# Reworked tail of the expert sum: the last two down projections written token-major onto an already transposed partial sum, with new bank, semaphore and copy order for the output

A Trainium2 kernel in raw Bass, reviewed for correctness before it was run.

## The reference

~~~python
import numpy as np
import jax
import jax.numpy as jnp
def _softmax(x, axis=-1):
    return jax.nn.softmax(x, axis=axis)
def _gelu(x):
    return jax.nn.gelu(x, approximate=True)
def _silu(x):
    return jax.nn.silu(x)
def _sigmoid(x):
    return jax.nn.sigmoid(x)
def _layernorm(x, axis=-1, eps=1e-05):
    m = jnp.mean(x, axis=axis, keepdims=True)
    v = jnp.var(x, axis=axis, keepdims=True)
    return (x - m) / jnp.sqrt(v + eps)
def _scatter_add(tgt, idx, src, axis=0):
    return tgt.at[idx].add(src)
def _segment_sum(src, seg, n):
    return jax.ops.segment_sum(src, seg, n)
kernel_name = 'mk_xattn_ffn_d1_seqx_r8_850fe9'
def setup_inputs(seed: int=0):
    np.random.seed(seed)
    _w = jnp.asarray
    def _rec_inputs():
        import jax
        import jax.numpy as jnp
        _rk = jax.random.key(seed)
        x = 7.22e-05 + 1 * jax.random.normal(jax.random.fold_in(_rk, 1), (32, 64, 128), jnp.float32)
        _lenS = 64 - jax.random.randint(jax.random.fold_in(_rk, 7), (32,), 0, max(1, 64 // 4) + 1, jnp.int32)
        _lenS2 = 64 - jax.random.randint(jax.random.fold_in(_rk, 8), (32,), 0, max(1, 64 // 4) + 1, jnp.int32)
        _ctx_1024P = jax.random.normal(jax.random.fold_in(_rk, 11), (32, 16, 128), jnp.float32)
        _ctx_1024c = jax.random.dirichlet(jax.random.fold_in(_rk, 511), 0.3 * jnp.ones((16,), jnp.float32), (32, 64))
        _ctx_1024t = jnp.einsum('bsk,bkd->bsd', _ctx_1024c, _ctx_1024P)
        _ctx_1024t = _ctx_1024t * jax.lax.rsqrt(jnp.mean(jnp.square(_ctx_1024t)) + 1e-12) * 0.953939
        ctx_1024 = 4.13588e-05 + 0.999923 * (_ctx_1024t + 0.3 * jax.random.normal(jax.random.fold_in(_rk, 611), (32, 64, 128), jnp.float32))
        _validS = jnp.arange(64)[None, :] < _lenS[:, None]
        _validS2 = jnp.arange(64)[None, :] < _lenS2[:, None]
        _causal = jnp.tril(jnp.ones((64, 64), dtype=bool))
        mask_BxS2_ff1 = jnp.where(jnp.ones((32, 64), dtype=bool), 1.0, 0.0).astype(jnp.float32)
        return (x, ctx_1024, mask_BxS2_ff1)
    x, ctx_1024, mask_BxS2_ff1 = _rec_inputs()
    def _L0_xattn_setup():
        import jax, jax.numpy as jnp
        import numpy as np
        B, S, D = (4, 256, 128)
        H, DK, DV, DFF = (8, 128, 128, 256)
        MASK_VALUE = -1e+30
        EPS = 1e-14
        def _layernorm(x, g, b):
            mean = jnp.mean(x, axis=-1, keepdims=True)
            var = jnp.mean(jnp.square(x - mean), axis=-1, keepdims=True)
            return (x - mean) / jnp.sqrt(var + EPS) * g + b
        key = jax.random.key(seed)
        ks = jax.random.split(key, 10)
        def g(k, shape, scale=0.02):
            return jax.random.normal(k, shape, dtype=jnp.float32) * scale
        return {'query': jax.random.normal(ks[0], (B, S, D), dtype=jnp.float32), 'key': jax.random.normal(ks[1], (B, S, D), dtype=jnp.float32), 'value': jax.random.normal(ks[2], (B, S, D), dtype=jnp.float32), 'mask': jnp.ones((B, S), dtype=jnp.float32), 'Wq': g(ks[3], (H, D, DK)), 'Wk': g(ks[4], (H, D, DK)), 'Wv': g(ks[5], (H, D, DV)), 'Wo': g(ks[6], (H * DV, D)), 'W1': g(ks[7], (D, DFF)), 'b1': jnp.zeros((DFF,), dtype=jnp.float32), 'W2': g(ks[8], (DFF, D)), 'b2': jnp.zeros((D,), dtype=jnp.float32), 'gamma': jnp.ones((2,), dtype=jnp.float32), 'beta': jnp.zeros((2,), dtype=jnp.float32)}
    _L0_xattn_all = _L0_xattn_setup()
    _L0_xattn_in = {k: v for k, v in _L0_xattn_all.items() if k in ('Wq', 'Wk', 'Wv', 'Wo', 'W1', 'b1', 'W2', 'b2', 'gamma', 'beta')}
    del _L0_xattn_all
    def _L0_ffn_setup():
        import jax, jax.numpy as jnp
        import numpy as np
        B, S, D = (1, 256, 128)
        E, F = (16, 128)
        NG, TKG, K = (4, 2, 4)
        NSH = 2
        SCALE = 2.5
        STD = 0.02
        EPG = E // NG
        def _route(x_flat, router_w, bias):
            logits = x_flat.astype(jnp.float32) @ router_w.T
            scores = jax.nn.sigmoid(logits)
            s = scores + bias[None, :]
            sg = s.reshape(-1, NG, EPG)
            group_score = jax.lax.top_k(sg, 2)[0].sum(-1)
            gidx = jax.lax.top_k(group_score, TKG)[1]
            gmask = jnp.sum(jax.nn.one_hot(gidx, NG, dtype=jnp.float32), axis=1) > 0
            emask = jnp.repeat(gmask, EPG, axis=1)
            masked = jnp.where(emask, s, -1.0)
            topk_idx = jax.lax.top_k(masked, K)[1]
            tw = jnp.take_along_axis(scores, topk_idx, axis=1)
            tw = tw / (tw.sum(-1, keepdims=True) + 1e-20)
            tw = tw * SCALE
            return (topk_idx, tw)
        key = jax.random.key(seed)
        ks = jax.random.split(key, 8)
        return {'hidden_states': jax.random.normal(ks[0], (B, S, D), jnp.float32), 'router_w': jax.random.normal(ks[1], (E, D), jnp.float32) * STD, 'bias': jnp.zeros((E,), jnp.float32), 'gate_w': jax.random.normal(ks[2], (E, D, F), jnp.float32) * STD, 'up_w': jax.random.normal(ks[3], (E, D, F), jnp.float32) * STD, 'down_w': jax.random.normal(ks[4], (E, F, D), jnp.float32) * STD, 'sh_gate_w': jax.random.normal(ks[5], (D, NSH * F), jnp.float32) * STD, 'sh_up_w': jax.random.normal(ks[6], (D, NSH * F), jnp.float32) * STD, 'sh_down_w': jax.random.normal(ks[7], (NSH * F, D), jnp.float32) * STD}
    _L0_ffn_all = _L0_ffn_setup()
    _L0_ffn_in = {k: v for k, v in _L0_ffn_all.items() if k in ('router_w', 'bias', 'gate_w', 'up_w', 'down_w', 'sh_gate_w', 'sh_up_w', 'sh_down_w')}
    del _L0_ffn_all
    return {'x': x, 'ctx_1024': ctx_1024, 'mask_BxS2_ff1': mask_BxS2_ff1, 'L0_xattn_Wq': _L0_xattn_in['Wq'], 'L0_xattn_Wk': _L0_xattn_in['Wk'], 'L0_xattn_Wv': _L0_xattn_in['Wv'], 'L0_xattn_Wo': _L0_xattn_in['Wo'], 'L0_xattn_W1': _L0_xattn_in['W1'], 'L0_xattn_b1': _L0_xattn_in['b1'], 'L0_xattn_W2': _L0_xattn_in['W2'], 'L0_xattn_b2': _L0_xattn_in['b2'], 'L0_xattn_gamma': _L0_xattn_in['gamma'], 'L0_xattn_beta': _L0_xattn_in['beta'], 'L0_ffn_router_w': _L0_ffn_in['router_w'], 'L0_ffn_bias': _L0_ffn_in['bias'], 'L0_ffn_gate_w': _L0_ffn_in['gate_w'], 'L0_ffn_up_w': _L0_ffn_in['up_w'], 'L0_ffn_down_w': _L0_ffn_in['down_w'], 'L0_ffn_sh_gate_w': _L0_ffn_in['sh_gate_w'], 'L0_ffn_sh_up_w': _L0_ffn_in['sh_up_w'], 'L0_ffn_sh_down_w': _L0_ffn_in['sh_down_w']}
def reference(x, ctx_1024, mask_BxS2_ff1, L0_xattn_Wq, L0_xattn_Wk, L0_xattn_Wv, L0_xattn_Wo, L0_xattn_W1, L0_xattn_b1, L0_xattn_W2, L0_xattn_b2, L0_xattn_gamma, L0_xattn_beta, L0_ffn_router_w, L0_ffn_bias, L0_ffn_gate_w, L0_ffn_up_w, L0_ffn_down_w, L0_ffn_sh_gate_w, L0_ffn_sh_up_w, L0_ffn_sh_down_w):
    import jax
    import jax.numpy as jnp
    def _L0_xattn_ref(query, key, value, mask, Wq, Wk, Wv, Wo, W1, b1, W2, b2, gamma, beta):
        import jax, jax.numpy as jnp
        import numpy as np
        B, S, D = (4, 256, 128)
        H, DK, DV, DFF = (8, 128, 128, 256)
        MASK_VALUE = -1e+30
        EPS = 1e-14
        def _layernorm(x, g, b):
            mean = jnp.mean(x, axis=-1, keepdims=True)
            var = jnp.mean(jnp.square(x - mean), axis=-1, keepdims=True)
            return (x - mean) / jnp.sqrt(var + EPS) * g + b
        q = jnp.einsum('bsd,hdk->bhsk', query, Wq)
        k = jnp.einsum('btd,hdk->bhtk', key, Wk)
        v = jnp.einsum('btd,hdv->bhtv', value, Wv)
        A = jnp.einsum('bhsk,bhtk->bhst', q, k)
        m = mask[:, None, None, :]
        A = m * A + (1.0 - m) * MASK_VALUE
        A = jax.nn.softmax(A, axis=-1)
        o = jnp.einsum('bhst,bhtv->bshv', A, v).reshape(query.shape[0], query.shape[1], -1)
        proj = o @ Wo
        x = _layernorm(value + proj, gamma[0], beta[0])
        ffn = jax.nn.relu(x @ W1 + b1) @ W2 + b2
        x = _layernorm(x + ffn, gamma[1], beta[1])
        return x
    def _L0_ffn_ref(hidden_states, router_w, bias, gate_w, up_w, down_w, sh_gate_w, sh_up_w, sh_down_w):
        import jax, jax.numpy as jnp
        import numpy as np
        B, S, D = (1, 256, 128)
        E, F = (16, 128)
        NG, TKG, K = (4, 2, 4)
        NSH = 2
        SCALE = 2.5
        STD = 0.02
        EPG = E // NG
        def _route(x_flat, router_w, bias):
            logits = x_flat.astype(jnp.float32) @ router_w.T
            scores = jax.nn.sigmoid(logits)
            s = scores + bias[None, :]
            sg = s.reshape(-1, NG, EPG)
            group_score = jax.lax.top_k(sg, 2)[0].sum(-1)
            gidx = jax.lax.top_k(group_score, TKG)[1]
            gmask = jnp.sum(jax.nn.one_hot(gidx, NG, dtype=jnp.float32), axis=1) > 0
            emask = jnp.repeat(gmask, EPG, axis=1)
            masked = jnp.where(emask, s, -1.0)
            topk_idx = jax.lax.top_k(masked, K)[1]
            tw = jnp.take_along_axis(scores, topk_idx, axis=1)
            tw = tw / (tw.sum(-1, keepdims=True) + 1e-20)
            tw = tw * SCALE
            return (topk_idx, tw)
        x = hidden_states.reshape(-1, D)
        topk_idx, tw = _route(x, router_w, bias)
        combine = (jax.nn.one_hot(topk_idx, E, dtype=tw.dtype) * tw[..., None]).sum(1)
        h = jnp.einsum('td,edf->etf', x, gate_w)
        u = jnp.einsum('td,edf->etf', x, up_w)
        y = jnp.einsum('etf,efd->etd', jax.nn.silu(h) * u, down_w)
        routed = jnp.einsum('etd,te->td', y, combine)
        sh = jax.nn.silu(x @ sh_gate_w) * (x @ sh_up_w) @ sh_down_w
        return (routed + sh).reshape(hidden_states.shape)
    x = x + _L0_xattn_ref(_layernorm(x, axis=-1), ctx_1024, ctx_1024, mask_BxS2_ff1, L0_xattn_Wq, L0_xattn_Wk, L0_xattn_Wv, L0_xattn_Wo, L0_xattn_W1, L0_xattn_b1, L0_xattn_W2, L0_xattn_b2, L0_xattn_gamma, L0_xattn_beta)
    x = x + _L0_ffn_ref(_layernorm(x, axis=-1), L0_ffn_router_w, L0_ffn_bias, L0_ffn_gate_w, L0_ffn_up_w, L0_ffn_down_w, L0_ffn_sh_gate_w, L0_ffn_sh_up_w, L0_ffn_sh_down_w)
    return x
_drawn_inputs = setup_inputs
def setup_inputs(seed=0):
    import zlib
    import numpy as np
    out = dict(_drawn_inputs(seed))
    spreads = {'L0_xattn_b1': (0.0, 0.76),
     'L0_xattn_b2': (0.0, 0.1),
     'L0_xattn_gamma': (1.0, 0.2),
     'L0_xattn_beta': (0.0, 0.35),
     'L0_ffn_bias': (0.0, 0.8)}
    factors = {'L0_xattn_Wq': 5.081,
     'L0_xattn_Wk': 5.062,
     'L0_ffn_router_w': 8.0,
     'L0_ffn_gate_w': 8.0,
     'L0_ffn_up_w': 8.0,
     'L0_ffn_down_w': 8.0,
     'L0_ffn_sh_gate_w': 8.0,
     'L0_ffn_sh_up_w': 8.0,
     'L0_ffn_sh_down_w': 8.0}
    for name, (base, spread) in spreads.items():
        noise = np.random.default_rng([zlib.crc32(name.encode()), seed]).standard_normal(out[name].shape)
        drawn = base * np.exp(spread * noise) if base else spread * noise
        out[name] = jnp.asarray(drawn.astype(out[name].dtype))
    for name, factor in factors.items():
        out[name] = (out[name] * factor).astype(out[name].dtype)
    return out
~~~

## The kernel before

This version passed the check below.

Parts that the change does not touch are left out, as marked.

~~~python
from contextlib import ExitStack
import concourse.bass as bass
import concourse.mybir as mybir
import numpy as np
F32 = mybir.dt.float32
F32R = mybir.dt.float32r
ALU = mybir.AluOpType
ACT = mybir.ActivationFunctionType
AX = mybir.AxisListType
P = 128
NB, SEQ = 32, 64
T = NB * SEQ
NT = T // P
CH = 4
TPC = NT // CH
CW = T // CH
BPC = NB // CH
NH = 8
HP = NH // 2
NF = 2
NSH = 2
NE = 16
NX = NSH + NE
NG, EPG = 4, 4
TOPK = 4
MARK, TAKEN = 3.0e38, -3.0e38
ROUTE_SCALE = 2.5
BIG = 1.0e30
EPS_IN, EPS_ATTN = 1e-5, 1e-14
SRING = 3
LAG = 4
SPLIT_FROM = 36
RING = 4
GU = 2 * P
VEC = 4 + P + NE
def build(nc, x, x_cols, ctx_in, mask_tok, mask_pairs, w_attn, w_gu, w_dn, small, w1, w2, vec, out):
    es = ExitStack()
    with es:
        def sb(name, shape, dt=F32):
            return es.enter_context(nc.sbuf_tensor(name, shape, dt))
        def sem(name):
            return es.enter_context(nc.semaphore(name))
        with ExitStack() as soft:
            def early(name, shape):
                return soft.enter_context(nc.sbuf_tensor(name, shape, F32))
# ... lines 46 to 99 left out
        dn_flat = w_flat[:, 0:NX * P]
        dn = dn_flat.rearrange("p (e d) -> p e d", d=P)
        BATCH_E = 6
        stage = w_flat[:, NX * P:NX * P + BATCH_E * GU].rearrange("p (e n) -> p e n", n=GU)
        k_flat = [k[:].rearrange("p b h s -> p (b h s)") for k in k_T]
        o_flat = [o[:].rearrange("p a h d -> p (a h d)") for o in o_T]
        HALF = T // 2
        comb = [k_flat[0][:, i * HALF:(i + 1) * HALF] for i in range(RING)]
        dn_hi = key_room[:, 0:NX * P]
        act = [k_flat[1][:, i * CW:(i + 1) * CW] for i in range(4)]
        silu = [x_T[:, i * CW:(i + 1) * CW] for i in range(2)]
        s_u = [x_T[:, i * CW:(i + 1) * CW] for i in range(2, 4)]
        acc_out = [o_flat[c // 2][:, c % 2 * CW:(c % 2 + 1) * CW] for c in range(CH)]
        comb_dram = nc.dram_tensor("comb_dram", [2, NE, T // 2], F32, kind="Internal").ap()
        BATCH = [(0, NT // 2), (NT // 2, NT // 2)]
# ... lines 115 to 120 left out
        SCRATCH = 172 * (NT // 2)
        class Scratch:
            def __init__(self, b):
                self.n = n = BATCH[b][1]
                room, at = ((k_flat[0], BPC * CW - SCRATCH), (k_flat[1], 4 * CW))[b]
                def take(width):
                    nonlocal at
                    at += n * width
                    return room[:, at - n * width:at].rearrange("p (t e) -> p t e", e=width)
                self.score, self.biased, self.kept_score, self.m_tmp = (take(NE) for _ in range(4))
                self.choice, self.taken = (take(NE + 8 - TOPK) for _ in range(2))
# ... lines 132 to 135 left out
        bank = [es.enter_context(nc.psum_tensor(f"bank{i}", [P, CW], F32)) for i in range(8)]
        o_bank = bank[2:4]
        sc_bank, t_bank, av_bank, post_bank = bank[4], bank[5], bank[6], bank[7]
        acc = [bank[3], bank[6], bank[2], bank[7]]
        key_bank = bank[0:2]
        h_bank, u_bank = bank[0:2], bank[4:6]
        ld_x0, ld_x1, ld_x = sem("ld_x0"), sem("ld_x1"), sem("ld_x")
        ld_xt = [sem(f"ld_xt{i}") for i in range(3)]
# ... lines 144 to 146 left out
        ld_dn, ld_gu = sem("ld_dn"), sem("ld_gu")
        ld_w = [[sem(f"ld_w0{q}") for q in range(HP)], [sem(f"ld_w1{half}") for half in range(2)]]
        const_step, ident_done = sem("const_step"), sem("ident_done")
        mask_done, ctx_m_ready = sem("mask_done"), sem("ctx_m_ready")
# ... lines 151 to 163 left out
        o_full = [sem(f"o_full{i}") for i in range(2)]
        o_taken = [sem(f"o_taken{i}") for i in range(2)]
        sc_full, sc_taken, max_ready = sem("sc_full"), sem("sc_taken"), sem("max_ready")
        sub_ready, exp_ready = sem("sub_ready"), sem("exp_ready")
        sum_ready, rsum_ready = sem("sum_ready"), sem("rsum_ready")
        prob_ready, t_full, prob_T_ready = sem("prob_ready"), sem("t_full"), sem("prob_T_ready")
        av_full, y_ready = sem("av_full"), sem("y_ready")
        post_full, post_free = sem("post_full"), sem("post_free")
        xm_full, mT_lo_ready = sem("xm_full"), sem("mT_lo_ready")
        logits_full, logits_ready = sem("logits_full"), sem("logits_ready")
        x1_b2_ready, x_beta_ready = sem("x1_b2_ready"), sem("x_beta_ready")
        mT_hi_ready, xm_T_ready = sem("mT_hi_ready"), sem("xm_T_ready")
        sigmoid_ready, route_step, route_done = sem("sigmoid_ready"), sem("route_step"), sem("route_done")
        comb_turned, comb_T_ready, comb_stored = sem("comb_turned"), sem("comb_T_ready"), sem("comb_stored")
        comb_loaded = [sem(f"comb_loaded{i}") for i in range(RING)]
        gu_hi_ready, gu_lo_ready = sem("gu_hi_ready"), sem("gu_lo_ready")
        dn_hi_ready, dn_lo_ready = sem("dn_hi_ready"), sem("dn_lo_ready")
        act_hi_ready, act_lo_ready = sem("act_hi_ready"), sem("act_lo_ready")
        h_full, u_full, down_full = sem("h_full"), sem("u_full"), sem("down_full")
        silu_ready, s_u_ready, weighed_ready = sem("silu_ready"), sem("s_u_ready"), sem("weighed_ready")
        acc_copied = [sem(f"acc_copied{i}") for i in range(CH)]
        out_turned, out_ready, stored = sem("out_turned"), sem("out_ready"), sem("stored")
        fold_bank = [bank[6], bank[5], bank[2], bank[3], bank[2], bank[3]]
        def ctx_use(c):
            return c * (1 + HP) + 1
        def key_use(c, h):
            return ctx_use(c) + 1 + h // 2 if h % 2 == 0 else c * HP + h // 2 + 1
        def order(a, b):
            first = [(e, c) for c in (a, b) for e in range(NSH)]
            last = [(e, c) for c in (a, b) for e in (NX - 2, NX - 1)]
            return first + [(e, c) for e in range(NSH, NX - 2) for c in (a, b)] + last
        STEPS = order(0, 1) + order(2, 3)
        N = len(STEPS)
        per_half = N // 2
        def weighted(n):
            return STEPS[n][0] >= NSH
        def weighed_count(n):
            return sum(weighted(m) for m in range(n + 1))
        DN_PIECES = [(a, min(a + CW, NX * P)) for a in range(0, NX * P, CW)]
        SPLIT_TO = N - 3
        def split(n):
            return SPLIT_FROM <= n < SPLIT_TO
        def split_count(n):
            return n - SPLIT_FROM + 1
        def first_of(c):
            return STEPS.index((0, c))
        def last_of(c):
            return STEPS.index((NX - 1, c))
        def ring_use(e, half):
            return half * NE + e - NSH
        def ring_done(u):
            half, e = u // NE, u % NE + NSH
            return weighed_count(STEPS.index((e, 2 * half + 1)))
        SPLITS = [3, 4, 5, 7, 8, 9, 11, 12, 13]
        POSTS = 4
        def post_count(c, k):
            return c * POSTS + k
        last_bank = [h_bank[0], u_bank[0]]
        xm_bank = [post_bank, post_bank, bank[2], bank[2]]
        comb_bank = [bank[2], bank[2]]
        block = es.enter_context(nc.Block())
        @block.sync
        def _(sp):
            half_p = P // 2
            def context(a, b, ld):
                sp.dma_start(ctx_all[:, a * TPC:b * TPC, :], ctx_in[:, a * TPC:b * TPC, :]).then_inc(ld, 16)
            def swapped(a, b, ld):
                for r in range(2):
                    sp.dma_start(ctx_swap[r * half_p:(r + 1) * half_p, a * TPC:b * TPC, :],
                                 ctx_in[(1 - r) * half_p:(2 - r) * half_p, a * TPC:b * TPC, :]).then_inc(ld, 16)
            def rows(a, b, ld):
                sp.dma_start(x_all[:, a * TPC:b * TPC, :], x[:, a * TPC:b * TPC, :]).then_inc(ld, 16)
            sp.dma_start(mask_col[:], mask_tok).then_inc(ld_mask_col, 16)
            def columns(a, b, ld):
                sp.dma_start(x_T[:, a * CW:b * CW], x_cols[:, a * CW:b * CW]).then_inc(ld, 16)
            sp.wait_ge(ld_w[0][1], 16)
            rows(0, 1, ld_x0)
            context(1, 2, ld_c1)
            for r in range(2):
                sp.dma_start(mask_add[r * half_p:(r + 1) * half_p].rearrange("p t s -> p (t s)"),
                             mask_pairs[r].partition_broadcast(half_p)).then_inc(ld_mask, 16)
            for half in range(2):
                sp.dma_start(w_in[:, 1, half], w_attn[:, 1, half]).then_inc(ld_w[1][half], 16)
            swapped(0, 1, ld_swap0)
            rows(1, 2, ld_x1)
# ... lines 249 to 258 left out
            for i in range(NX // BATCH_E):
# ... lines 260 to 262 left out
                if i == 0:
                    sp.dma_start(dn, w_dn).then_inc(ld_dn, 16)
            def load_weights(u):
                if u >= RING:
                    sp.wait_ge(weighed_ready, ring_done(u - RING))
                sp.dma_start(comb[u % RING], comb_dram[u // NE, u % NE:u % NE + 1, :].rearrange("o t -> (o t)")
                             .partition_broadcast(P)).then_inc(comb_loaded[u % RING], 16)
            def store(c, half=None):
                first, count = (0, TPC) if half is None else (half * 2, 2)
                tiles = slice(c * TPC + first, c * TPC + first + count)
                sp.wait_ge(out_ready, c + 1 + (half or 0))
                sp.dma_start(out[:, tiles, :], x2[:, tiles, :]).then_inc(stored, 16)
            for b in range(2):
# ... lines 276 to 285 left out
            store(2)
            for half in range(2):
                store(CH - 1, half)
            sp.wait_ge(stored, 16 * (CH + 1))
        @block.gpsimd
        def _(pool):
            def inverse_root(n, c):
# ... lines 293 to 295 left out
                if n == 0:
                    now = slice(c * TPC, (c + 1) * TPC)
                    pool.tensor_tensor(rstd_in[:, now], var_in[:, now], neg_half[:], ALU.pow).then_inc(rstd_ready[n], 1)
                    return
                pool.tensor_tensor(rstd[n][:], var_eps[n][:], neg_half[:], ALU.pow).then_inc(rstd_step[n], 1)
                steps = 1 if n == 3 else 2
                before = c if n == 2 and c < 2 else steps * c - (2 if n == 2 else 0)
                pool.wait_ge(rstd_step[n], before + 1)
                if n == 2 and c < 2:
                    pool.tensor_scalar(rstd_g[n][:], rstd[n][:], gam[:, 1:2], None, ALU.mult).then_inc(rstd_ready[n], 1)
                    return
                if n < 3:
                    pool.tensor_scalar(rstd_g[n][:], rstd[n][:], gam[:, n - 1:n], None, ALU.mult).then_inc(rstd_step[n], 1)
                    pool.wait_ge(rstd_step[n], before + 2)
                by = rstd if n == 3 else rstd_g
# ... lines 311 to 333 left out
            def bias_row_2():
                pool.wait_ge(ld_vec, 16)
                pool.tensor_scalar(b2_beta[:], b2_row, bet[:, 0:1], None, ALU.add).then_inc(b2_beta_ready, 1)
            def add_b2(c):
                pool.wait_ge(b2_beta_ready, 1)
# ... lines 339 to 343 left out
            def add_beta(c):
# ... lines 345 to 347 left out
                now = x_all[:, c * TPC:(c + 1) * TPC, :]
                pool.tensor_scalar(now, now, bet[:, 1:2], None, ALU.add).then_inc(x_beta_ready, 1)
            def mask_rows():
                pool.wait_ge(ld_mask, 32)
                pool.tensor_scalar(mask_add[:], mask_add[:], -1.0, BIG, ALU.add, ALU.mult).then_inc(mask_done, 1)
            def group_order():
                pool.memset(lower[:], 1.0).then_inc(const_step, 1)
                pool.wait_ge(const_step, 3)
                pool.affine_select(out=lower[:], in_=lower[:], compare_op=ALU.is_ge, fill=0.0, base=-1,
                                   pattern=[[1, NG], [-1, NG]], channel_multiplier=0).then_inc(const_step, 1)
            pool.memset(ident[:], 1.0).then_inc(const_step, 1)
            pool.wait_ge(const_step, 1)
            pool.affine_select(out=ident[:], in_=ident[:], compare_op=ALU.is_equal, fill=0.0, base=0,
# ... lines 361 to 381 left out
            def weigh(n):
                e, c = STEPS[n]
                pool.wait_ge(s_u_ready, n + 1)
                pool.wait_ge(down_full, n - 3)
                u = ring_use(e, c // 2)
                pool.wait_ge(comb_loaded[u % RING], 16 * (u // RING + 1))
                pool.tensor_tensor(act[n % 4], s_u[n % 2], comb[u % RING][:, c % 2 * CW:(c % 2 + 1) * CW], ALU.mult
                                   ).then_inc(weighed_ready, 1)
            for m in range(NT):
                c, p = divmod(m, TPC)
# ... lines 392 to 430 left out
        def _(a):
# ... lines 432 to 434 left out
            a.dma_start(ctx_all[:, 0:TPC, :], ctx_in[:, 0:TPC, :]).then_inc(ld_c0, 16)
            a.dma_start(x_T[:, 0:CW], x_cols[:, 0:CW]).then_inc(ld_xt[0], 16)
            for q in range(HP):
                quarter(q)
            def cT_high(c):
                a.wait_ge(key_full[0], ctx_use(c))
                if c:
                    for h in range(NH - 2, NH):
                        a.wait_ge(key_full[h % 2], key_use(c - 1, h))
                a.copy(cT_hi, key_bank[0][:]).then_inc(cT_hi_ready, 1)
            def key(c, h):
                i = h % 2
# ... lines 447 to 468 left out
            def heads_out(n, j):
                if n >= 2:
                    a.wait_ge(av_full, n - 1)
                a.wait_ge(o_full[j], n + 1)
                a.copy(o_T[n % 2][:, j].rearrange("p h s -> p (h s)"), o_bank[j][:]).then_inc(o_taken[j], 1)
            def exponent(n):
                a.wait_ge(sub_ready, n + 1)
                i = n % SRING
                a.activation(sc_m[i][:], sc_m[i][:], ACT.Exp).then_inc(exp_ready, 1)
            def spread(n):
                a.wait_ge(t_full, n + 1)
                if n >= 2:
                    for j in range(2):
                        a.wait_ge(o_full[j], n - 1)
                a.copy(prob_T[n % 2][:].rearrange("p h b s -> p (h b s)"), t_bank[:]).then_inc(prob_T_ready, 1)
            def turn_x1(c):
                if c == 0:
# ... lines 486 to 493 left out
            def take_xm(c):
                a.wait_ge(xm_full, c + 1)
                if c:
                    a.wait_ge(mT_lo_ready, c)
                    a.wait_ge(logits_full, c)
                a.copy(xm_T[:], xm_bank[c][:]).then_inc(xm_T_ready, 1)
            def mT_high(c):
                a.wait_ge(xm_T_ready, c + 1)
                a.copy(mT_hi[:, bass.ts(c, CW)], xm_T[:]).then_inc(mT_hi_ready, 1)
            def fold_high(i):
                if i < HP:
                    a.wait_ge(qk_c_ready, i + 1)
                    a.copy(qk_hi[:, 2 * i:2 * i + 2, :].rearrange("p h d -> p (h d)"), qk_c[i % 2][:]).then_inc(fold_hi, 1)
                else:
                    a.wait_ge(fold_done, i + 1)
# ... lines 509 to 511 left out
            def router_sigmoid(b):
                t0, tn = BATCH[b]
                a.wait_ge(logits_ready, (t0 + tn) // TPC)
                if b == 0:
                    a.activation(scratch[b].score, logits[:, t0:t0 + tn, :], ACT.Exp, scale=-1.0).then_inc(sigmoid_ready, 1)
                else:
                    a.activation(scratch[b].score, logits[:, t0:t0 + tn, :], ACT.Sigmoid).then_inc(sigmoid_ready, 1)
            def split_hi(i):
                a.wait_ge(ld_gu, 16 * (2 * i // BATCH_E + 1))
                at = 2 * i % BATCH_E
                a.copy(we_hi[:, 2 * i:2 * i + 2, :], stage[:, at:at + 2, :]).then_inc(gu_hi_ready, 1)
            fold_high(0)
            fold_high(1)
# ... lines 525 to 573 left out
            heads_out(NT - 1, 1)
            hidden(CH - 2, 1)
            def gate(n):
                a.wait_ge(h_full, n + 1)
                if n >= 2:
                    a.wait_ge(s_u_ready, n - 1)
                a.activation(silu[n % 2], h_bank[n % 2][:], ACT.Silu).then_inc(silu_ready, 1)
            def act_high(n):
                if weighted(n):
                    a.wait_ge(weighed_ready, weighed_count(n))
                else:
                    a.wait_ge(s_u_ready, n + 1)
                a.wait_ge(down_full, n - 3)
                a.copy(act_hi[n % LAG][:], act[n % 4]).then_inc(act_hi_ready, 1)
            def dn_high(i):
                lo, hi = DN_PIECES[i]
                if i == 0:
                    a.wait_ge(ld_dn, 16)
                    for h in range(2):
                        a.wait_ge(key_full[h], key_use(CH - 1, NH - 2 + h))
                a.copy(dn_hi[:, lo:hi], dn_flat[:, lo:hi]).then_inc(dn_hi_ready, 1)
            def copy_out(c, cols=slice(0, CW)):
                a.wait_ge(down_full, last_of(c) + 1)
                a.copy(acc_out[c][:, cols], acc[c][:, cols]).then_inc(acc_copied[c], 1)
            for i in range(len(DN_PIECES)):
                dn_high(i)
            for n in range(N):
                gate(n)
                for k in range(SPLIT_FROM, SPLIT_TO):
                    if k + (1 if k < 36 else 2) == n:
                        act_high(k)
                if n == 2:
                    normalise(2, CH - 2)
                if n == 3:
                    normalise(3, CH - 2)
                if n == 5:
                    take_xm(CH - 2)
                    mT_high(CH - 2)
                if n == 6:
                    normalise(1, CH - 1)
                if n == 7:
                    turn_x1(CH - 1)
                if n == 8:
                    hidden(CH - 1, 0)
                if n == 9:
                    hidden(CH - 1, 1)
                if n == 12:
                    normalise(2, CH - 1)
                if n == 15:
                    normalise(3, CH - 1)
                if n == 16:
                    take_xm(CH - 1)
                    mT_high(CH - 1)
                if n == 18:
                    router_sigmoid(1)
                if n == last_of(0) + LAG + 2:
                    copy_out(0)
                if n == last_of(1) + LAG + 2:
                    copy_out(1)
            copy_out(2)
            copy_out(3, slice(0, CW // 2))
            copy_out(3, slice(CW // 2, CW))
        @block.vector
        def _(v):
            def tokens(t, c):
                return t[:, c * TPC:(c + 1) * TPC, :]
            def statistics(n, c):
                if n == 0:
                    v.wait_ge((ld_x0, ld_x1, ld_x, ld_x)[c], 16)
                if c:
                    v.wait_ge(rstd_ready[n], c)
                if n == 1:
                    v.wait_ge(y_ready, (c + 1) * TPC)
                if n == 3:
                    v.wait_ge(x2_ready, c + 1)
                if n == 2:
                    v.wait_ge(post_free, post_count(c, POSTS))
                src = (tokens(x_all, c), tokens(y, c), z, tokens(x2, c))[n]
                for t in range(TPC):
                    last = v.bn_stats(stat[n][:, t, :], src[:, t, :])
                last.then_inc(stat_ready[n], 1)
                v.wait_ge(stat_ready[n], c + 1)
                for t in range(TPC):
                    last = v.bn_aggr(mean_var[n][:, t, :], stat[n][:, t, :])
                last.then_inc(mean_var_ready[n], 1)
                v.wait_ge(mean_var_ready[n], c + 1)
                if n in (1, 3) or n == 2 and c >= 2:
                    v.tensor_scalar(neg_mean[n][:], mean_var[n][:, :, 0], -1.0, None, ALU.mult)
                into = var_in[:, c * TPC:(c + 1) * TPC] if n == 0 else var_eps[n][:]
                v.tensor_scalar(into, mean_var[n][:, :, 1], EPS_ATTN if n in (1, 2) else EPS_IN, None,
                                ALU.add).then_inc(var_ready[n], 1)
            def normalise(n, c):
# ... lines 666 to 689 left out
            def maximum(n):
                i = n % SRING
                v.wait_ge(sc_taken, n + 1)
                v.tensor_reduce(nmax[i][:], sc_m[i][:], AX.X, ALU.max, negate=True).then_inc(max_ready, 1)
            def sum_of_exp(n):
                i = n % SRING
# ... lines 696 to 707 left out
            def mT_low(c):
                v.wait_ge(mT_hi_ready, c + 1)
                v.tensor_tensor(mT_lo[:, bass.ts(c, CW)], xm_T[:], mT_hi[:, bass.ts(c, CW)].bitcast(F32),
                                ALU.subtract).then_inc(mT_lo_ready, 1)
            def take_logits(c):
# ... lines 713 to 719 left out
            def centre(i):
                v.wait_ge(fold_done, i + 1)
                heads = slice(2 * i, 2 * i + 2)
                held = fold_bank[i][:, 0:GU].rearrange("p (h d) -> p h d", d=P)
                v.tensor_reduce(qk_sum[:, heads], held, AX.X, ALU.add).then_inc(qk_sum_ready, 1)
                v.wait_ge(qk_sum_ready, i + 1)
                if i >= 2:
# ... lines 727 to 783 left out
            def keep_experts(b):
                r = scratch[b]
                t0, tn = BATCH[b]
                for t in range(tn):
                    last = v.max(top8[:, t0 + t, :], r.choice[:, t, 0:NE])
                done(last)
                done(v.memset(top8[:, t0:t0 + tn, TOPK:], MARK))
# ... lines 791 to 793 left out
            def combine(b):
# ... lines 795 to 799 left out
                done(v.tensor_reduce(total, r.kept_score, AX.X, ALU.add))
                done(v.tensor_scalar(total, total, 1e-20, None, ALU.add))
                done(v.reciprocal(w_inv[:, t0:t0 + tn], total))
                v.scalar_tensor_tensor(comb_w[:, b].rearrange("p e t -> p t e"), r.kept_score, ROUTE_SCALE, by_token(w_inv, b, NE),
# ... lines 804 to 831 left out
                if p == 3 and c + 2 < CH:
                    cT_low(c + 2)
            def gate_up(n):
                v.wait_ge(silu_ready, n + 1)
                v.wait_ge(u_full, n + 1)
                if weighted(n):
                    if n >= 2 and weighted(n - 2):
                        v.wait_ge(weighed_ready, weighed_count(n - 2))
                    into = s_u[n % 2]
                else:
                    if n >= 4:
                        v.wait_ge(down_full, n - 3)
                    into = act[n % 4]
                v.tensor_tensor(into, u_bank[n % 2][:], silu[n % 2], ALU.mult).then_inc(s_u_ready, 1)
            def act_low(n):
                v.wait_ge(act_hi_ready, split_count(n))
                v.wait_ge(down_full, n - 3)
                v.tensor_tensor(act_lo[n % LAG][:], act[n % 4], act_hi[n % LAG][:].bitcast(F32), ALU.subtract
                                ).then_inc(act_lo_ready, 1)
            def add_out(c, half=None):
                first, count = (0, TPC) if half is None else (half * 2, 2)
                held = acc[c] if half is None else last_bank[half]
                rows = x2[:, c * TPC + first:c * TPC + first + count, :]
                v.wait_ge(out_turned, c + 1 + (half or 0))
                v.tensor_tensor(rows, held[:, first * P:(first + count) * P].rearrange("p (t d) -> p t d", d=P), rows,
                                ALU.add).then_inc(out_ready, 1)
            bias_scores(0)
            group_scores(0)
            add_ctx(NT - 3)
            keep_groups(0)
            add_ctx(NT - 2)
            keep_experts(0)
            combine(0)
            for n in range(N):
                gate_up(n)
                for k in range(SPLIT_FROM, SPLIT_TO):
                    if k + (1 if k < 36 else 2) == n:
                        act_low(k)
                if n == 0:
                    add_ctx(NT - 1)
                    add_ffn(CH - 2)
                if n == 1:
                    statistics(2, CH - 2)
                if n == 2:
                    take_combine(0)
# ... lines 877 to 903 left out
                if n == 26:
                    take_combine(1)
                if n == last_of(0) + LAG + 4:
                    add_out(0)
                if n == last_of(1) + LAG + 4:
                    add_out(1)
            add_out(2)
# ... lines 911 to 913 left out
        def _(pe):
            def three(dst, w_hi, w_lo, m_hi, m_lo, start, stop):
                pe.matmul(dst, w_hi, m_hi, start=start, stop=False)
                pe.matmul(dst, w_hi, m_lo, start=False, stop=False)
                return pe.matmul(dst, w_lo, m_hi, start=False, stop=stop)
            def turn_ctx(c):
                if c:
                    pe.wait_ge(key_free[0], ctx_use(c) - 1)
                else:
                    pe.wait_ge(ident_done, 1)
                pe.wait_ge(ctx_m_ready, c + 1)
                for t in range(TPC):
                    last = pe.transpose(key_bank[0][:, t * P:(t + 1) * P], ctx_m[:, t, :], ident[:])
                last.then_inc(key_full[0], 1)
            def key(c, h):
# ... lines 929 to 1010 left out
            def turn_xm(c):
                if c < 2:
                    post_bank_for(c, POSTS)
                elif c == 2:
                    pe.wait_ge(comb_T_ready, 1)
                else:
                    pe.wait_ge(logits_ready, 3)
                pe.wait_ge(norm_ready[3], c + 1)
                for t in range(TPC):
                    last = pe.transpose(xm_bank[c][:, t * P:(t + 1) * P], xm[:, t, :], ident[:])
                last.then_inc(xm_full, 1)
            def route(c):
# ... lines 1023 to 1029 left out
            def fold(i, part):
                pe.wait_ge(ld_w[i][part], 16)
                if i == 0:
                    half, heads, a, b = part // 2, range(part % 2 * 2, part % 2 * 2 + 2), 1, 0
                    into = fold_bank[part]
                else:
                    pe.wait_ge(fold_lo, HP - 1 + part)
                    half, heads, a, b = part, range(HP), 0, 1
                    into = fold_bank[HP + part]
                for k, h in enumerate(heads):
                    last = pe.matmul(into[:, k * P:(k + 1) * P], w_in[:, i, half, h, a, :], w_in[:, i, half, h, b, :],
                                     start=True, stop=True)
                last.then_inc(fold_done, 1)
            def turn_combine(b):
# ... lines 1044 to 1049 left out
                pe.transpose(comb_bank[b][0:tn * NE, 0:P], comb_w[:, b].rearrange("p e t -> p (e t)"),
                             ident[:]).then_inc(comb_turned, 1)
            def up(n):
                e, c = STEPS[n]
                if n == 0:
                    pe.wait_ge(key_free[0], key_use(CH - 1, NH - 2))
# ... lines 1056 to 1060 left out
                pe.wait_ge(mT_lo_ready, c + 1)
                cols = slice(c * CW, (c + 1) * CW)
                if n >= 2:
                    pe.wait_ge(silu_ready, n - 1)
                three(h_bank[n % 2][:], we_hi[:, e, 0:P], we_lo[:, e, 0:P], mT_hi[:, cols], mT_lo[:, cols],
                      True, True).then_inc(h_full, 1)
                if n >= 2:
                    pe.wait_ge(s_u_ready, n - 1)
                three(u_bank[n % 2][:], we_hi[:, e, P:GU], we_lo[:, e, P:GU], mT_hi[:, cols], mT_lo[:, cols],
                      True, True).then_inc(u_full, 1)
            def down(n):
                e, c = STEPS[n]
                if n == 0:
                    pe.wait_ge(ld_dn, 16)
                if n == 0:
                    pe.wait_ge(o_taken[1], NT)
                if n == first_of(1):
                    pe.wait_ge(y_ready, NT)
                if n == first_of(2):
                    pe.wait_ge(comb_T_ready, 2)
                if n == first_of(3):
                    post_bank_for(CH - 1, POSTS)
                start, stop = n == first_of(c), n == last_of(c)
                if split(n):
                    pe.wait_ge(dn_lo_ready, e * P // CW + 1)
                    pe.wait_ge(act_lo_ready, split_count(n))
                    cols = slice(e * P, (e + 1) * P)
                    three(acc[c][:], dn_hi[:, cols], dn_lo[:, cols], act_hi[n % LAG][:], act_lo[n % LAG][:], start, stop
                          ).then_inc(down_full, 1)
                    return
                if weighted(n):
                    pe.wait_ge(weighed_ready, weighed_count(n))
                else:
                    pe.wait_ge(s_u_ready, n + 1)
                pe.matmul(acc[c][:], dn[:, e, :], act[n % 4], start=start, stop=stop).then_inc(down_full, 1)
            def turn_out(c, half=None):
                into = acc[c] if half is None else last_bank[half]
                first, count = (0, TPC) if half is None else (half * 2, 2)
                pe.wait_ge(acc_copied[c], 1 if half is None else half + 1)
                for t in range(first, first + count):
                    last = pe.transpose(into[:, t * P:(t + 1) * P], acc_out[c][:, t * P:(t + 1) * P], ident[:])
                last.then_inc(out_turned, 1)
            fold(0, 0)
            fold(0, 1)
            turn_ctx(0)
            fold(0, 2)
            fold(0, 3)
            for h in range(6):
                key(0, h)
            key(0, 6)
            key(0, 7)
            turn_ctx(1)
            for m in range(NT):
                c, p = divmod(m, TPC)
                ahead = c + 1 < CH
                scores(m)
                if ahead:
                    key(c + 1, 2 * p)
                if m == 0:
                    fold(1, 0)
                if p == 0 and c >= 2:
                    turn_x1(c - 2)
                if p == 1 and c >= 2:
                    ffn_down(c - 2)
# ... lines 1125 to 1156 left out
            for n in range(2, N):
# ... lines 1158 to 1163 left out
                if n == 8:
                    turn_x1(CH - 1)
                if n == 9:
                    ffn_up(CH - 1, 0)
                if n == 10:
                    ffn_up(CH - 1, 1)
                if n == 12:
                    ffn_down(CH - 1)
                if n == 17:
                    turn_xm(CH - 1)
                if n == 18:
                    route(CH - 1)
                if n == 26:
                    turn_combine(1)
                if n == last_of(0) + LAG + 4:
                    turn_out(0)
                if n == last_of(1) + LAG + 4:
                    turn_out(1)
                up(n)
                if n >= LAG:
                    down(n - LAG)
            for n in range(N - LAG, N - 1):
                down(n)
            turn_out(2)
            down(N - 1)
            turn_out(3, 0)
            turn_out(3, 1)
def layout(x, ctx_1024, mask_BxS2_ff1, L0_xattn_Wq, L0_xattn_Wk, L0_xattn_Wv, L0_xattn_Wo, L0_xattn_W1, L0_xattn_b1,
           L0_xattn_W2, L0_xattn_b2, L0_xattn_gamma, L0_xattn_beta, L0_ffn_router_w, L0_ffn_bias, L0_ffn_gate_w,
           L0_ffn_up_w, L0_ffn_down_w, L0_ffn_sh_gate_w, L0_ffn_sh_up_w, L0_ffn_sh_down_w):
    def tiles(a):
        return np.asarray(a).reshape(NT, P, P).transpose(1, 0, 2)
    mask = np.asarray(mask_BxS2_ff1)
    wq, wk, wv = (np.asarray(w).transpose(2, 0, 1) for w in (L0_xattn_Wq, L0_xattn_Wk, L0_xattn_Wv))
    wo = np.asarray(L0_xattn_Wo).reshape(NH, P, P).transpose(1, 0, 2)
    pairs = [np.stack(two, axis=2).reshape(P, 2, HP, 2, P) for two in ((wq, wk), (wv, wo))]
    shared = [np.asarray(w).reshape(P, NSH, P) for w in (L0_ffn_sh_gate_w, L0_ffn_sh_up_w)]
    shared.append(np.asarray(L0_ffn_sh_down_w).reshape(NSH, P, P).transpose(1, 0, 2))
    routed = [np.asarray(w).transpose(1, 0, 2) for w in (L0_ffn_gate_w, L0_ffn_up_w, L0_ffn_down_w)]
    small = np.zeros((P, P), mask.dtype)
    small[:, 0:NE] = np.asarray(L0_ffn_router_w).T
    small[:, NE:NE + NF] = np.asarray(L0_xattn_b1).reshape(NF, P).T
    return dict(
        x=tiles(x), x_cols=np.asarray(x).reshape(T, P).T, ctx_in=tiles(ctx_1024), mask_tok=mask.reshape(NT, P).T,
        mask_pairs=mask.reshape(NT, 2, SEQ).transpose(1, 0, 2).reshape(2, NT * SEQ),
        w_attn=np.stack(pairs, axis=1),
        w_gu=np.concatenate([np.concatenate(shared[0:2], axis=2), np.concatenate(routed[0:2], axis=2)], axis=1),
        w_dn=np.concatenate([shared[2], routed[2]], axis=1),
# ... lines 1212 to 1215 left out
def kernel(**inputs):
    import concourse.bacc as bacc
    from concourse.bass_utils import run_bass_kernel_spmd
    nc = bacc.Bacc("TRN2", target_bir_lowering=False, num_devices=1)
    arrays, args = {}, {}
    for name, laid in layout(**inputs).items():
        a = np.ascontiguousarray(laid)
        arrays[f"in_{name}"] = a
        args[name] = nc.dram_tensor(f"in_{name}", a.shape, mybir.dt.from_np(a.dtype), kind="ExternalInput").ap()
    out = nc.dram_tensor("out_x", (P, NT, P), F32, kind="ExternalOutput").ap()
    build(nc, out=out, **args)
    r = run_bass_kernel_spmd(nc, [arrays], core_ids=[0])
    return np.ascontiguousarray(r.results[0]["out_x"].transpose(1, 0, 2)).reshape(NB, SEQ, P)
~~~

## The change

The change shortens the tail after the last expert step. The accumulator of chunk 3 is closed two steps early, at `last_main(3)`, copied out and transposed by identity matmuls into `acc[1]`, a bank that is free once `add_out(1)` has read it. The last two down projections swap their operands, so they add token-major results straight onto that transposed sum and need no copy or transpose of their own. A new semaphore, `last_full`, hands the finished result to the Vector engine in two halves so that the final adds and stores can begin early.

~~~diff
--- before.py
+++ after.py
@@ -181,8 +181,9 @@
         act_hi_ready, act_lo_ready = sem("act_hi_ready"), sem("act_lo_ready")
         h_full, u_full, down_full = sem("h_full"), sem("u_full"), sem("down_full")
         silu_ready, s_u_ready, weighed_ready = sem("silu_ready"), sem("s_u_ready"), sem("weighed_ready")
         acc_copied = [sem(f"acc_copied{i}") for i in range(CH)]
+        last_full = sem("last_full")
         out_turned, out_ready, stored = sem("out_turned"), sem("out_ready"), sem("stored")
         fold_bank = [bank[6], bank[5], bank[2], bank[3], bank[2], bank[3]]
         def ctx_use(c):
             return c * (1 + HP) + 1
@@ -208,8 +209,10 @@
         def first_of(c):
             return STEPS.index((0, c))
         def last_of(c):
             return STEPS.index((NX - 1, c))
+        def last_main(c):
+            return max(n for n in range(N - 2) if STEPS[n][1] == c)
         def ring_use(e, half):
             return half * NE + e - NSH
         def ring_done(u):
             half, e = u // NE, u % NE + NSH
@@ -217,9 +220,9 @@
         SPLITS = [3, 4, 5, 7, 8, 9, 11, 12, 13]
         POSTS = 4
         def post_count(c, k):
             return c * POSTS + k
-        last_bank = [h_bank[0], u_bank[0]]
+        last_bank = acc[1]
         xm_bank = [post_bank, post_bank, bank[2], bank[2]]
         comb_bank = [bank[2], bank[2]]
         block = es.enter_context(nc.Block())
         @block.sync
@@ -591,11 +594,11 @@
                     a.wait_ge(ld_dn, 16)
                     for h in range(2):
                         a.wait_ge(key_full[h], key_use(CH - 1, NH - 2 + h))
                 a.copy(dn_hi[:, lo:hi], dn_flat[:, lo:hi]).then_inc(dn_hi_ready, 1)
-            def copy_out(c, cols=slice(0, CW)):
-                a.wait_ge(down_full, last_of(c) + 1)
-                a.copy(acc_out[c][:, cols], acc[c][:, cols]).then_inc(acc_copied[c], 1)
+            def copy_out(c):
+                a.wait_ge(down_full, last_main(c) + 1)
+                a.copy(acc_out[c], acc[c][:]).then_inc(acc_copied[c], 1)
             for i in range(len(DN_PIECES)):
                 dn_high(i)
             for n in range(N):
                 gate(n)
@@ -629,11 +632,10 @@
                 if n == last_of(0) + LAG + 2:
                     copy_out(0)
                 if n == last_of(1) + LAG + 2:
                     copy_out(1)
+            copy_out(3)
             copy_out(2)
-            copy_out(3, slice(0, CW // 2))
-            copy_out(3, slice(CW // 2, CW))
         @block.vector
         def _(v):
             def tokens(t, c):
                 return t[:, c * TPC:(c + 1) * TPC, :]
@@ -849,11 +851,14 @@
                 v.tensor_tensor(act_lo[n % LAG][:], act[n % 4], act_hi[n % LAG][:].bitcast(F32), ALU.subtract
                                 ).then_inc(act_lo_ready, 1)
             def add_out(c, half=None):
                 first, count = (0, TPC) if half is None else (half * 2, 2)
-                held = acc[c] if half is None else last_bank[half]
+                held = acc[c] if half is None else last_bank
                 rows = x2[:, c * TPC + first:c * TPC + first + count, :]
-                v.wait_ge(out_turned, c + 1 + (half or 0))
+                if half is None:
+                    v.wait_ge(out_turned, c + 1)
+                else:
+                    v.wait_ge(last_full, half + 1)
                 v.tensor_tensor(rows, held[:, first * P:(first + count) * P].rearrange("p (t d) -> p t d", d=P), rows,
                                 ALU.add).then_inc(out_ready, 1)
             bias_scores(0)
             group_scores(0)
@@ -1079,9 +1084,9 @@
                 if n == first_of(2):
                     pe.wait_ge(comb_T_ready, 2)
                 if n == first_of(3):
                     post_bank_for(CH - 1, POSTS)
-                start, stop = n == first_of(c), n == last_of(c)
+                start, stop = n == first_of(c), n == last_main(c)
                 if split(n):
                     pe.wait_ge(dn_lo_ready, e * P // CW + 1)
                     pe.wait_ge(act_lo_ready, split_count(n))
                     cols = slice(e * P, (e + 1) * P)
@@ -1092,15 +1097,27 @@
                     pe.wait_ge(weighed_ready, weighed_count(n))
                 else:
                     pe.wait_ge(s_u_ready, n + 1)
                 pe.matmul(acc[c][:], dn[:, e, :], act[n % 4], start=start, stop=stop).then_inc(down_full, 1)
-            def turn_out(c, half=None):
-                into = acc[c] if half is None else last_bank[half]
-                first, count = (0, TPC) if half is None else (half * 2, 2)
-                pe.wait_ge(acc_copied[c], 1 if half is None else half + 1)
-                for t in range(first, first + count):
-                    last = pe.transpose(into[:, t * P:(t + 1) * P], acc_out[c][:, t * P:(t + 1) * P], ident[:])
+            def turn_out(c):
+                pe.wait_ge(acc_copied[c], 1)
+                for t in range(TPC):
+                    last = pe.transpose(acc[c][:, t * P:(t + 1) * P], acc_out[c][:, t * P:(t + 1) * P], ident[:])
                 last.then_inc(out_turned, 1)
+            def turn_last():
+                pe.wait_ge(acc_copied[CH - 1], 1)
+                pe.wait_ge(out_ready, 2)
+                for t in range(TPC):
+                    now = slice(t * P, (t + 1) * P)
+                    pe.matmul(last_bank[:, now], acc_out[CH - 1][:, now], ident[:], start=t == 0, stop=False)
+            def down_tokens(n):
+                pe.wait_ge(weighed_ready, weighed_count(n))
+                for t in range(TPC):
+                    now = slice(t * P, (t + 1) * P)
+                    last = pe.matmul(last_bank[:, now], act[n % 4][:, now], dn[:, STEPS[n][0], :],
+                                     start=False, stop=n == N - 1 and t == TPC - 1)
+                    if n == N - 1 and t % 2 == 1:
+                        last.then_inc(last_full, 1)
             fold(0, 0)
             fold(0, 1)
             turn_ctx(0)
             fold(0, 2)
@@ -1181,14 +1198,14 @@
                     turn_out(1)
                 up(n)
                 if n >= LAG:
                     down(n - LAG)
-            for n in range(N - LAG, N - 1):
+            for n in range(N - LAG, N - 2):
                 down(n)
+            turn_last()
             turn_out(2)
-            down(N - 1)
-            turn_out(3, 0)
-            turn_out(3, 1)
+            down_tokens(N - 2)
+            down_tokens(N - 1)
 def layout(x, ctx_1024, mask_BxS2_ff1, L0_xattn_Wq, L0_xattn_Wk, L0_xattn_Wv, L0_xattn_Wo, L0_xattn_W1, L0_xattn_b1,
            L0_xattn_W2, L0_xattn_b2, L0_xattn_gamma, L0_xattn_beta, L0_ffn_router_w, L0_ffn_bias, L0_ffn_gate_w,
            L0_ffn_up_w, L0_ffn_down_w, L0_ffn_sh_gate_w, L0_ffn_sh_up_w, L0_ffn_sh_down_w):
     def tiles(a):
~~~

## The check

The check is the build for the chip, then a run in the instruction-level simulator with its race detector on. The run must end, and the outputs must be finite and agree with the reference within bounds. The ways it can end:

A. it passes
B. a data race: two accesses to the same memory (SBUF, PSUM or DRAM) that nothing orders, a PSUM bank conflict among them
C. a semaphore race: a wait that different increments can meet, or an increment or clear that is not ordered with a wait and can change what the wait sees
D. deadlock or hang: instructions wait on each other for ever, whether the build finds the cycle, the simulator stops, or the run times out
E. NaN or inf turns up in an output or on the way
F. wrong values: finite, but they differ from the reference by more than the check allows
G. a read of memory that was never written or still holds another tile's data, or an access out of bounds
H. the build refuses the kernel: no space, an operand or instruction that the hardware rules do not allow, or a check of the builder such as low-precision accumulation
I. the chip stops the program with an error

## The review, before the run

**Step numbers.** `N` is 72. Steps 68 to 71 are (16,2), (17,2), (16,3), (17,3). So `last_main` gives 33, 35, 69 and 67 for chunks 0 to 3. `SPLIT_TO` is 69, so steps 70 and 71 were already unsplit fp32 products of `dn` and `act`.

**`down_full`.** It now ends at 70, after `down(69)`. The largest visible waits are 70 (`copy_out(2)`) and 68 (`copy_out(3)` and `weigh(71)`). None of them starves.

**Deadlock.**
- ACT runs `copy_out(3)` and then `copy_out(2)`; their counts, 68 and 70, come from PE work that needs neither copy.
- `turn_last` needs `acc_copied[3]` at 1 and `out_ready` at 2. Both are met without later PE work.
- `down_tokens` needs `weighed_ready` at up to 64, and Pool reaches that with `down_full` at 68.

**Other counts.**
- `out_turned` reaches 3, and `add_out(2)` waits for 3.
- `last_full` reaches 2, matching waits of 1 and 2.
- `out_ready` still reaches 5, for stores at 3, 4 and 5.

**Reuse of `acc[1]` (bank 6).** Its last earlier reader is `add_out(1)`, and `pe.wait_ge(out_ready, 2)` orders the rewrite behind it. The shown code has no other user of bank 6 this late.

**Layout.** `matmul(last_bank[:, now], acc_out[3][:, now], ident)` gives the transpose. `matmul(last_bank[:, now], act[:, now], dn[:, e, :])` gives [token, d]. The two agree.

**Written bits.** Only t=0 of `turn_last` has `start=True`, which clears the bits of the whole bank. The blocks t=1..3 find clear bits and overwrite, and `down_tokens` then accumulates on all four. The Trainium skill's PSUM page gives exactly this idiom. No second start falls in that bank.

**`acc_out` and `act`.** `acc_out[2]` and `acc_out[3]` are disjoint halves of `o_flat[1]`. `act[2]` and `act[3]` are guarded by `weighed_ready`. Precision is that of the old fp32 path.

**Least trusted: the half-bank handoff in `down_tokens(N - 1)`.** The four matmuls of step 71 write columns 0:128, 128:256, 256:384 and 384:512 of one tensor, `last_bank = acc[1]`. The line `if n == N - 1 and t % 2 == 1: last.then_inc(last_full, 1)` raises the semaphore after t=1, and PE goes on to t=2 and t=3 without a wait.

On the Vector side, `v.wait_ge(last_full, half + 1)` with half=0 passes at 1. The add then reads columns 0:256 of the same bank on all 128 partitions. Nothing orders that read against PE's writes to columns 256:512.

The bytes are disjoint, but the bank and quadrants are the same. The PSUM page says that a TensorE write and a VectorE access in one bank and quadrant collide even at disjoint columns.

Timing does not hide it. `add_out(2)` is released before eight fp32 matmuls of bank 6 begin, so DVE is probably already waiting when t=1 finishes. Its 256-element read would then run beside t=2 and t=3.

The old code used `last_bank = [h_bank[0], u_bank[0]]`. Both halves would have fitted in one bank, but two banks let DVE read one while PE wrote the other. The change loses that separation. The second half is safe because `last_full` reaches 2 only after t=3.

A smaller doubt is that half 0 is read before any `stop=True`. The PSUM page says that the hardware allows a synchronised read in mid-group.

The remaining way to pass is a detector that compares bytes rather than banks. A cure would be to release both halves after t=3, or to give each half its own bank.

Chances: A 24%, B 66%, C 1%, D 2%, E 1%, F 2%, G 1%, H 2%, I 1%.

Forecast: B

## The result

The version failed with a data race.

~~~text
PsumBankConflict: PSUM bank conflict (core 0): DVE READ(bank6) and the earlier PE WRITE(bank6) both use PSUM bank 6, partitions 0-31, and nothing orders them: the earlier instruction is PE instruction #1098 and engine DVE is only synchronized with PE instructions through #1096. Two engines may not access one 2048-byte PSUM bank within the same 32-partition quadrant at the same time, reads included and whether or not their bytes overlap (here partitions 0-127 on PE and 0-127 on DVE): the bank is one single-ported RAM per partition and the hardware does not arbitrate. On trn2 the NEFF runs to completion and NRT reports TRAINIUM_NC_ERROR_TYPE_PSUM_COLLISION (NRT_EXEC_COMPLETED_WITH_ERR, code 1004), a colliding read can return corrupted data and a colliding Activation or DVE write is mostly dropped; measured for every pairing of a PE write, an Activation read or write and a DVE read or write in one block, clean across quadrants and across banks. Order the two with a semaphore wait, or put them on different banks. (neuron-cc's scheduler fences such pairs, in a pass concourse does not run; Tile serializes the accesses to each PSUM bank.)
Prior Instruction I-4140 :  PE Matmult out=[dt.float32@bank6_set+384:[[512, 128], [1, 128]]] in=[dt.float32@w_in_set+2176:[[4096, 128], [1, 128]], dt.float32@k_T1_set+1920:[[4096, 128], [1, 128]]] start_tensor_calc=False stop_tensor_calc=True tile_size=(128, 128) tile_position=(0, 0)  update:S[last_full]++1
Current Instruction I-2385 : DVE TensorTensor wait:S[last_full]>=1 out=[dt.float32@ctx_all_set+1536:[[2048, 128], [1, 256]]] in=[dt.float32@bank6_set:[[512, 128], [1, 256]], dt.float32@ctx_all_set+1536:[[2048, 128], [1, 256]]] op=AluOpType.add  update:S[out_ready]++1
~~~

## The repair

A later version passed the same check. Against the failing version:

~~~diff
--- before.py
+++ after.py
@@ -215,19 +215,19 @@
         def ring_use(e, half):
             return half * NE + e - NSH
         def ring_done(u):
             half, e = u // NE, u % NE + NSH
             return weighed_count(STEPS.index((e, 2 * half + 1)))
         SPLITS = [3, 4, 5, 7, 8, 9, 11, 12, 13]
         POSTS = 4
         def post_count(c, k):
             return c * POSTS + k
-        last_bank = acc[1]
+        last_bank = [acc[0], acc[1]]
         xm_bank = [post_bank, post_bank, bank[2], bank[2]]
         comb_bank = [bank[2], bank[2]]
         block = es.enter_context(nc.Block())
         @block.sync
         def _(sp):
             half_p = P // 2
             def context(a, b, ld):
                 sp.dma_start(ctx_all[:, a * TPC:b * TPC, :], ctx_in[:, a * TPC:b * TPC, :]).then_inc(ld, 16)
             def swapped(a, b, ld):
@@ -846,19 +846,19 @@
                     into = act[n % 4]
                 v.tensor_tensor(into, u_bank[n % 2][:], silu[n % 2], ALU.mult).then_inc(s_u_ready, 1)
             def act_low(n):
                 v.wait_ge(act_hi_ready, split_count(n))
                 v.wait_ge(down_full, n - 3)
                 v.tensor_tensor(act_lo[n % LAG][:], act[n % 4], act_hi[n % LAG][:].bitcast(F32), ALU.subtract
                                 ).then_inc(act_lo_ready, 1)
             def add_out(c, half=None):
                 first, count = (0, TPC) if half is None else (half * 2, 2)
-                held = acc[c] if half is None else last_bank
+                held = acc[c] if half is None else last_bank[half]
                 rows = x2[:, c * TPC + first:c * TPC + first + count, :]
                 if half is None:
                     v.wait_ge(out_turned, c + 1)
                 else:
                     v.wait_ge(last_full, half + 1)
                 v.tensor_tensor(rows, held[:, first * P:(first + count) * P].rearrange("p (t d) -> p t d", d=P), rows,
                                 ALU.add).then_inc(out_ready, 1)
             bias_scores(0)
             group_scores(0)
@@ -1102,25 +1102,25 @@
                 pe.wait_ge(acc_copied[c], 1)
                 for t in range(TPC):
                     last = pe.transpose(acc[c][:, t * P:(t + 1) * P], acc_out[c][:, t * P:(t + 1) * P], ident[:])
                 last.then_inc(out_turned, 1)
             def turn_last():
                 pe.wait_ge(acc_copied[CH - 1], 1)
                 pe.wait_ge(out_ready, 2)
                 for t in range(TPC):
                     now = slice(t * P, (t + 1) * P)
-                    pe.matmul(last_bank[:, now], acc_out[CH - 1][:, now], ident[:], start=t == 0, stop=False)
+                    pe.matmul(last_bank[t // 2][:, now], acc_out[CH - 1][:, now], ident[:], start=t % 2 == 0, stop=False)
             def down_tokens(n):
                 pe.wait_ge(weighed_ready, weighed_count(n))
                 for t in range(TPC):
                     now = slice(t * P, (t + 1) * P)
-                    last = pe.matmul(last_bank[:, now], act[n % 4][:, now], dn[:, STEPS[n][0], :],
-                                     start=False, stop=n == N - 1 and t == TPC - 1)
+                    last = pe.matmul(last_bank[t // 2][:, now], act[n % 4][:, now], dn[:, STEPS[n][0], :],
+                                     start=False, stop=n == N - 1 and t % 2 == 1)
                     if n == N - 1 and t % 2 == 1:
                         last.then_inc(last_full, 1)
             fold(0, 0)
             fold(0, 1)
             turn_ctx(0)
             fold(0, 2)
             fold(0, 3)
             for h in range(6):
                 key(0, h)
~~~

## Which parts matter

Each of these was run through the same check:

- only the part of the repair at lines 855 to 855 (from `held = acc[c] if half is None else last_bank`) of the failing version: was refused by the build ("IndexError: too many indices for AP: access pattern is 1-dimensional, but 2 were indexed /   line 1243, in kernel: build(nc, out=out, **args) /   line 638, in build: @block.vector")
- only the part of the repair at lines 1111 to 1111 (from `pe.matmul(last_bank[:, now], acc_out[CH - 1][:, now], ident[:], start=`) of the failing version: was refused by the build ("IndexError: too many indices for AP: access pattern is 1-dimensional, but 2 were indexed /   line 1243, in kernel: build(nc, out=out, **args) /   line 918, in build: @block.tensor")
- only the part of the repair at lines 1116 to 1117 (from `last = pe.matmul(last_bank[:, now], act[n % 4][:, now], dn[:, STEPS[n]`) of the failing version: was refused by the build ("IndexError: too many indices for AP: access pattern is 1-dimensional, but 2 were indexed /   line 1243, in kernel: build(nc, out=out, **args) /   line 918, in build: @block.tensor")
- the repair without its part at lines 224 to 224 (from `last_bank = acc[1]`) of the failing version: was refused by the build ("IndexError: too many indices for AP: access pattern is 1-dimensional, but 2 were indexed /   line 1243, in kernel: build(nc, out=out, **args) /   line 638, in build: @block.vector")

## Why

**The lines.** Three pieces of the change combine. `last_bank = acc[1]` puts both halves of the last chunk's result in `bank[6]`. `if n == N - 1 and t % 2 == 1:` followed by `last.then_inc(last_full, 1)` releases the first half after t=1. `v.wait_ge(last_full, half + 1)` lets `add_out(3, 0)` pass at 1.

**The order of events.** In `down_tokens(N - 1)`, PE issues four matmuls into columns 0:128, 128:256, 256:384 and 384:512. The second raises `last_full` to 1. PE then continues with t=2 and t=3 and waits for nothing. DVE's add for half 0 reads columns 0:256 of the same bank on partitions 0-127.

The message fits this count. The prior write is at `bank6_set+384`, which is t=3. Its operand `w_in_set+2176` is 17 × 128, so expert 17. Its operand `k_T1_set+1920` is 3 × 512 + 384, so `act[3]` at t=3; that is step 71. It is PE #1098 and carries the second `last_full` increment.

DVE is synchronized through #1096. Two instructions back from t=3 is t=1, the one whose increment meets the wait `S[last_full]>=1`. The DVE output at `ctx_all_set+1536` is tile 12 (1536 / 128), the first tile of chunk 3's first half.

The bytes are disjoint, since columns 0:256 are read and 384:512 written. The rule goes by bank and 32-partition quadrant, and all four quadrants are shared. By the same count #1097 (t=2) is unordered too; why the tool names t=3 is not shown.

**The repair.** `last_bank = [acc[0], acc[1]]` places half 0 in `bank[3]` and half 1 in `bank[6]`. The indices `last_bank[t // 2]` on PE and `last_bank[half]` on DVE carry this through. After t=1 of step 71, PE writes only `bank[6]`, while DVE's add for half 0 reads PSUM only in `bank[3]`. Half 1 is read after `last_full` reaches 2, which is after t=3.

`bank[3]` is free by then: `pe.wait_ge(out_ready, 2)` follows both `add_out(0)` and `add_out(1)`. This cures the conflict, since no wait was loosened and the two engines no longer share a bank in this handoff.

`start=t % 2 == 0` belongs to the move. Each bank now needs its own clear of the written bits. Without one at t=2, `bank[6]` would keep the bits that `turn_out(1)` left set, at least those of its last transpose in columns 384:512, and a new block on such columns would add onto old output. That variant was not run by itself. The matching `stop` closes each bank's group; no run shows whether it matters.

**What the runs of parts decide.** Each part run alone, and the repair without `last_bank = [acc[0], acc[1]]`, was refused with an `IndexError`, because a single bank cannot be indexed as a list. They show that each indexed line needs the list line. They do not separate the effect of the bank split from that of `start` or `stop`. The list line alone was not run.

The rest of the original change, such as `last_main`, the order of the copies and the swapped operands, is unchanged in the passing version, so it does not by itself cause the failure. Raising `last_full` only after t=3 would also order the pair within one bank; not run.

## On a chip

Yes, if the add overlaps PE's t=2 or t=3 in time, which the code permits and its order makes likely. The Trainium skill's PSUM page reports measurements on trn2 of such accesses to one bank and quadrant, disjoint columns included: the run ends with status 1004 and colliding reads mostly return wrong data, which here would reach the output rows of chunk 3's first half. This kernel itself was not run on a chip.

## The review in hindsight

The forecast was right, and for the reason the tool gives. The deciding step was to ask what PE does after the first `last_full` increment: "PE goes on to t=2 and t=3 without a wait". The review then compared banks and quadrants instead of columns. Its remark that the old `last_bank = [h_bank[0], u_bank[0]]` kept the halves in two banks pointed at what the change lost.

The second cure it named, "to give each half its own bank", is the one the passing version uses. A detail is missing there. The review had found the single `start` at t=0 correct for one bank, but did not say that two banks need two starts. Its first cure, releasing both halves after t=3, remains not run.

## What to carry to other kernels

When a result is handed over in pieces so that the reader can begin early, ask what the writer does after the first signal. If it goes on writing the same PSUM bank in the same 32-partition quadrant without waiting for the reader, the handoff is a conflict even though the columns are disjoint. Give each piece its own bank, after checking that bank's other users, or signal only after the last write to the bank. When an accumulation is split over two banks, give each bank its own first matmul with `start`, because the clear covers one bank only, in the quadrants that matmul writes.
